# A change to a kernel

A Trainium2 kernel in raw Bass. Each change is traced through the code before it is run; then its result is given, and at the end why.

## The inputs

From the reference program:

~~~python
kernel_name = 'mk_gnn_preln_d2_gnn_r32_5d701c'
~~~

The reference program's inputs, by name, type and shape:

~~~text
x: float32 [3125, 160]
src: int32 [53125]
dst: int32 [53125]
edge_attr_16: float32 [53125, 16]
edge_attr_4: float32 [53125, 4]
node_vec1: float32 [3125, 1]
L0_gnn_gamma_s: float32 [64]
L0_gnn_beta_s: float32 [64]
L0_gnn_gamma_v: float32 [32]
L0_gnn_Ws_src: float32 [64, 64]
L0_gnn_Wv_src: float32 [32, 32]
L0_gnn_Ws_dst: float32 [64, 64]
L0_gnn_Wv_dst: float32 [32, 32]
L0_gnn_W_rbf: float32 [16, 224]
L0_gnn_W_alpha: float32 [96, 64]
L0_gnn_alpha_dot: float32 [1, 4, 16]
L0_gnn_Ws_val: float32 [96, 64]
L0_gnn_Wv_val: float32 [128, 32]
L0_gnn_Wg: float32 [64, 32]
L0_gnn_w2_ss: float32 [64]
L0_gnn_w2_sv: float32 [64]
L0_gnn_w2_vs: float32 [32]
L0_gnn_w2_vv0: float32 [32]
L0_gnn_w2_vv1: float32 [32]
L0_gnn_Ws_vlin: float32 [96, 64]
L0_gnn_Wv_vlin: float32 [128, 32]
L0_gnn_Wps: float32 [64, 64]
L0_gnn_Wpv: float32 [32, 32]
L1_gnn_wm000: float32 [64, 1, 64]
L1_gnn_wm011: float32 [64, 1, 32]
L1_gnn_wm101: float32 [32, 1, 32]
L1_gnn_wm110: float32 [32, 1, 64]
L1_gnn_lm0: float32 [64, 64]
L1_gnn_lm1: float32 [32, 32]
L1_gnn_wu000: float32 [64, 64, 64]
L1_gnn_wu011: float32 [64, 32, 32]
L1_gnn_wu101: float32 [32, 64, 32]
L1_gnn_wu110: float32 [32, 32, 64]
L1_gnn_lu0: float32 [64, 64]
L1_gnn_lu1: float32 [32, 32]
~~~

## The kernel

This version passes the check below. Parts that the changes do not touch are left out, as marked.

~~~python
from contextlib import ExitStack
import concourse.bass as bass
from concourse import mybir
F32 = mybir.dt.float32
BF16 = mybir.dt.bfloat16
I32 = mybir.dt.int32
ALU = mybir.AluOpType
ACT = mybir.ActivationFunctionType
AX = mybir.AxisListType
N, E = 3125, 53125
CS, CV = 64, 32
D = CS + 3 * CV
H = 4
# ... lines 14 to 17 left out
T = 4
# ... lines 19 to 28 left out
Q = 128
EP = 53248
GE = EP // (T * Q)
WE = T * Q
# ... lines 33 to 36 left out
Y_AT, R_AT, DST_AT, POS_AT, RANK_AT = 2, 6, 23, 24, 25
HI, LO = 49, 64
# ... lines 39 to 41 left out
O_BANK, F_BANK, L_BANK = 0, (1, 0, 1, 0), (5, 1, 0, 5, 0)
# ... lines 43 to 53 left out
        self.sem, self.per = sem, per
    def value(self, g, k=None):
        return g.number(self.per, self.per if k is None else k + 1)
class Ring:
    def __init__(self, sems, per):
        self.sems, self.per = sems, per
    def of(self, g):
        return self.sems[g.off % len(self.sems)]
    def value(self, g, k=None):
        n = len(self.sems)
        return g.i * (g.stride // n * self.per) + (g.off // n + 1) * self.per
class Group:
    def __init__(self, i, off, stride=2, end=G):
        self.i, self.off, self.stride, self.end = i, off, stride, end
        self.b = off % 2
    def back(self, n):
        return Group(self.i, self.off - n, self.stride, self.end)
    def ahead(self, n):
        return self.back(-n)
    def number(self, per, plus=0):
        return self.i * (self.stride * per) + (self.off * per + plus)
    def exists(self):
        return not (isinstance(self.i, int) and not 0 <= self.off < self.end)
def wait(eng, event, g, k=None):
    if not g.exists():
        return
    if isinstance(event, Ring):
        eng.wait_ge(event.of(g), event.value(g))
    else:
        eng.wait_ge(event.sem, event.value(g, k))
class Count:
    def __init__(self, sem, step=1):
        self.sem, self.step, self.n = sem, step, 0
    def __call__(self, ins):
        self.n += self.step
        ins.then_inc(self.sem, self.step)
        return self.n
    def wait(self, eng, n=None):
        eng.wait_ge(self.sem, self.n if n is None else n)
def build(nc, x, src, dst, edge4, edges, dst_at, w, out):
    ctx = ExitStack()
    with ctx:
# ... lines 96 to 99 left out
        def event(name, per=1):
# ... lines 101 to 109 left out
        in_order = dram("in_order", (EP, PAY))
        ranks = dram("ranks", (HI * LO,), I32)
# ... lines 112 to 114 left out
        ps = ctx.enter_context(nc.psum_tensor("ps", [128, 8, 512], F32))
        xs = sb("xs", [P, NT, D])
        hs = sb("hs", [P, NT, D])
        ident = sb("ident", [128, 128])
        before = sb("before", [128, 128])
        first_row = sb("first_row", [128, 128])
        places = sb("places", [128, 128])
        after = sb("after", [HI, HI])
# ... lines 123 to 127 left out
        cut = {"at": 0}
        def part(width, dt=F32):
            a = cut["at"]
            cut["at"] = a + width
            assert cut["at"] <= 42000, cut["at"]
            v = room[:, a:a + width]
            return v if dt == F32 else v.bitcast(dt)
# ... lines 135 to 170 left out
        local = [part(T * Q).rearrange("p (t e) -> p t e", t=T) for _ in range(2)]
# ... lines 172 to 179 left out
        b_step = part(128)[0:1]
        b_end = part(H * (TB + 1))[0:1].rearrange("p (h t) -> p h t", h=H)
        b_start = part(H * (TB + 1))[0:1].rearrange("p (h t) -> p h t", h=H)
        b_into = part(2 * H * TB)[0:1].rearrange("p (k c) -> p k c", k=2)
        b_rest = part(2 * H)[0:1].rearrange("p (k h) -> p k h", k=2)
        b_was = part(1)[0:1]
        b_carry = part(2 + H)
        b_max = part(128)
        b_rank0 = part(TB)
        b_prev0 = part(1)
        place = part(TB)
        hop = part(TB)
        rank0_i = part(TB, I32)
        edge_end = cut["at"]
        cut["at"] = w_at = max(node_end, edge_end)
        wl_all = part(5 * 128)
        wL = [wl_all[0:64, k * 128:(k + 1) * 128] for k in range(5)]
        wX0, wX4 = part(128), part(128)
        wV = [part(32) for _ in range(3)]
        wV4 = part(96)
        wG = part(96)
        wLr = part(H)
        wUg, wUs = part(UW), part(CS + CV)
        w2col = part(8)
        l0_end = cut["at"]
        hi, lo = part(GE * T), part(GE * T)
# ... lines 206 to 211 stand in the diff
        n_rank_i = part(LO, I32)[0:HI]
        sort_at = cut["at"]
        cut["at"] = 0
        s_pay = [part(T * PAY).rearrange("p (t c) -> p t c", t=T) for _ in range(4)]
        s_hi = [part(T * HI).rearrange("p (t c) -> p t c", t=T) for _ in range(2)]
        s_lo = [part(T * LO).rearrange("p (t c) -> p t c", t=T) for _ in range(2)]
        s_hiT = [part(WE)[0:HI] for _ in range(2)]
# ... lines 219 to 225 stand in the diff
        cleared = sem("cleared")
        weights_loaded = Count(sem("weights_loaded"), 16)
        dve_step, pool_step = sem("dve_step"), sem("pool_step")
        weights_scaled = sem("weights_scaled")
        var_ready, std_ready = sem("var_ready"), sem("std_ready")
        consts_made = sem("consts_made")
        nn_ready = sem("nn_ready")
        nn_taken, nodes_turned, turned_kept = event("nn_taken"), event("nodes_turned", 2), event("turned_kept", 2)
        projected, projection_kept = event("projected"), event("projection_kept")
        tables_stored = sem("tables_stored")
        settled = [sem("pool_settled"), sem("sync_settled"), sem("tensor_settled")]
        dst_loaded = sem("dst_loaded")
        many_made, many_added = event("many_made", 2), event("many_added")
        totals_made, offsets_made, base_made = sem("totals_made"), sem("offsets_made"), sem("base_made")
        def settle(eng, k):
            eng.sem_inc(settled[k], 1)
        def fold(ap):
            return ap.rearrange("(p t) c -> p (t c)", p=P)
        src_v, dst_v = src.rearrange("(p t) -> p t", p=P), dst.rearrange("(p t) -> p t", p=P)
        y_v = fold(edge4)
        def norm(dve, dv, raw, res, c, root, relu, stat, tmp, var_ready, std_ready):
            bc = lambda k: stat[:, k, :].unsqueeze(2).broadcast_to([P, NT, c])
            dv(nc.vector.tensor_reduce(stat[:, 0, :], raw, AX.X, ALU.add))
            dv.wait(dve)
# ... lines 250 to 255 left out
            dv(nc.vector.tensor_reduce(stat[:, 2, :], tmp[:, :, 0:c], AX.X, ALU.add))
# ... lines 257 to 286 left out
        def turn(pe, j, tile, taken, turned, kept):
# ... lines 288 to 290 left out
            nc.tensor.transpose(ps[:, b, 0:P], tile[b][:, 0:128], ident[0:P, 0:P]).then_inc(turned.sem, 1)
            nc.tensor.transpose(ps[0:32, b, 128:128 + P], tile[b][:, 128:D], ident[0:P, 0:P]).then_inc(turned.sem, 1)
        def keep_turned(act, j, left, right, turned, kept, used):
# ... lines 294 to 296 left out
            nc.scalar.activation(left[b][:, 0:P], ps[:, b, 0:P], ACT.Copy).then_inc(kept.sem, 1)
            nc.scalar.activation(right[b][0:32, 0:P], ps[0:32, b, 128:128 + P], ACT.Copy).then_inc(kept.sem, 1)
# ... lines 299 to 304 left out
        with nc.Block() as block:
            @block.sync
            def _(sp):
# ... lines 308 to 365 left out
                sp.dma_start(ranks.rearrange("(p c) -> p c", p=HI), n_rank_i).then_inc(tables_stored, 16)
# ... lines 367 to 372 left out
            def _(pool):
# ... lines 374 to 376 left out
                nc.gpsimd.memset(wB, 0.0).then_inc(cleared, 1)
                nc.gpsimd.memset(ident[:, :], 0.0).then_inc(pool_step, 1)
                nc.gpsimd.memset(before[:, :], 1.0).then_inc(pool_step, 1)
                nc.gpsimd.memset(first_row[:, :], 1.0).then_inc(pool_step, 1)
                nc.gpsimd.memset(after[:, :], 1.0).then_inc(pool_step, 1)
                nc.gpsimd.memset(zero_row, 0.0).then_inc(consts_made, 1)
                nc.gpsimd.iota(pcol_i[:, :], pattern=[[0, 1]], base=N, channel_multiplier=1).then_inc(pool_step, 1)
                nc.gpsimd.iota(prow_i[:, :], pattern=[[0, 1]], base=0, channel_multiplier=1).then_inc(pool_step, 1)
                pool.wait_ge(pool_step, 7)
                nc.gpsimd.tensor_copy(places[:, :], places_i).then_inc(consts_made, 1)
                nc.gpsimd.tensor_copy(pcol[:, :], pcol_i[:, :]).then_inc(consts_made, 1)
                nc.gpsimd.tensor_copy(prow[:, :], prow_i[:, :]).then_inc(consts_made, 1)
                nc.gpsimd.affine_select(out=ident[:, :], in_=ident[:, :], compare_op=ALU.not_equal, fill=1.0,
                                        base=0, pattern=[[-1, 128]], channel_multiplier=1).then_inc(consts_made, 1)
                nc.gpsimd.affine_select(out=before[:, :], in_=before[:, :], compare_op=ALU.is_gt, fill=0.0,
                                        base=0, pattern=[[-1, 128]], channel_multiplier=1).then_inc(consts_made, 1)
                nc.gpsimd.affine_select(out=first_row[:, :], in_=first_row[:, :], compare_op=ALU.is_equal, fill=0.0,
                                        base=0, pattern=[[0, 128]], channel_multiplier=1).then_inc(consts_made, 1)
                nc.gpsimd.affine_select(out=after[:, :], in_=after[:, :], compare_op=ALU.is_gt, fill=0.0,
                                        base=0, pattern=[[1, HI]], channel_multiplier=-1).then_inc(consts_made, 1)
                pool.wait_ge(nn_ready, 4)
                take_tiles(pool, n_tile, nn, nn_taken, nodes_turned)
            @block.vector
            def _(dve):
                dv = Count(dve_step)
                dve.wait_ge(dst_loaded, 16)
                dve.wait_ge(consts_made, 8)
                dv(nc.vector.tensor_scalar(cut_i, dst_i, 6, None, ALU.arith_shift_right))
                dv.wait(dve)
                dv(nc.vector.tensor_copy(hi, cut_i))
                dv.wait(dve)
                dv(nc.vector.tensor_scalar(cut_i, dst_i, 63, None, ALU.bitwise_and))
                dv.wait(dve)
                dv(nc.vector.tensor_copy(lo, cut_i))
                dv.wait(dve)
                def hots(c):
                    wait(dve, many_added, c.back(2))
                    v = many[c.b]
                    for o, at, n in ((v[:, 0:16 * HI], hi, HI), (v[:, 16 * HI:], lo, LO)):
                        nc.vector.tensor_tensor(o.rearrange("p (t c) -> p t c", t=16),
                                                at[:, bass.ds(c.number(16), 16)].unsqueeze(2).broadcast_to([Q, 16, n]),
                                                places[:, 0:n].unsqueeze(1).broadcast_to([Q, 16, n]),
                                                ALU.is_equal).then_inc(many_made.sem, 1)
# ... lines 420 to 426 stand in the diff
                for k, v in enumerate((n_hist, n_there)):
                    nc.vector.tensor_reduce(n_total[:, k:k + 1], v, AX.X, ALU.add).then_inc(totals_made, 1)
                    dv(nc.vector.tensor_tensor_scan(n_upto[:, k * LO:(k + 1) * LO], v, n_zero, 0.0, ALU.add, ALU.add))
                dve.wait_ge(offsets_made, 1)
                dv(nc.vector.tensor_copy(n_off, ps[0:HI, 5, 0:2]))
                dv.wait(dve)
                for k, v in enumerate((n_hist, n_there)):
# ... lines 434 to 439 stand in the diff
                nc.vector.tensor_scalar(n_rank, n_rank, float(NOWHERE), None, ALU.add).then_inc(base_made, 1)
                dve.wait_ge(base_made, 4)
                nc.vector.tensor_copy(n_rank_i, n_rank).then_inc(base_made, 1)
                dve.wait_ge(inputs_loaded, 64)
                norm(dve, dv, xs[:, :, :], hs[:, :, :], D, 1, True, stat, tmp, var_ready, std_ready)
                sn = stage[:, :, 0:CS]
                norm(dve, dv, hs[:, :, 0:CS], sn, CS, 2, False, stat, tmp, var_ready, std_ready)
                row = lambda a, b: gam[0:P, a:b].unsqueeze(1).broadcast_to([P, NT, b - a])
                dv(nc.vector.tensor_tensor(sn, sn, row(0, CS), ALU.mult))
                dv.wait(dve)
                nc.vector.tensor_tensor(nn[:, :, SC:SC + CS], sn, row(CS, 2 * CS), ALU.add).then_inc(nn_ready, 1)
                vec = hs[:, :, CS:D]
                dv(nc.vector.tensor_tensor(tmp[:, :, 0:3 * CV], vec, vec, ALU.mult))
                dv.wait(dve)
                dv(nc.vector.tensor_reduce(stat[:, 2, :], tmp[:, :, 0:3 * CV], AX.X, ALU.add))
                dv.wait(dve)
                nc.vector.tensor_scalar(stat[:, 3, :], stat[:, 2, :], 1.0 / CV, EPS, ALU.mult, ALU.add).then_inc(var_ready, 1)
                dve.wait_ge(std_ready, 3)
                dv(nc.vector.reciprocal(stat[:, 5, :], stat[:, 4, :]))
                dv.wait(dve)
                dv(nc.vector.tensor_tensor(tmp[:, :, 0:3 * CV], vec,
                                           stat[:, 5, :].unsqueeze(2).broadcast_to([P, NT, 3 * CV]), ALU.mult))
                dv.wait(dve)
                for o, i in to_rows(nn, tmp[:, :, 0:3 * CV]):
# ... lines 464 to 481 left out
                    for r, c, n, k, f in ((j, s_at, CS, 1, 0.5 * S3), (b, plus, CV, 2, 0.5 * S2), (a, minus, CV, 2, -0.5 * S2)):
                        mul(wUg[32 * r:32 * r + 32, at + c:at + c + n], w2col[32 * r:32 * r + 32, k:k + 1], f)
                for ins in sc:
                    ins.then_inc(weights_scaled, 1)
                dve.wait_ge(weights_scaled, len(sc))
            @block.scalar
            def _(act):
                for r in (1, 2, 3):
                    root_of(act, r)
                act.wait_ge(weights_loaded.sem, weights_loaded.n)
                def body(j, new, old):
                    g = j.back(1)
                    if new:
                        keep_turned(act, j, nA, nB, nodes_turned, turned_kept, projected)
                    if old:
                        wait(act, projected, g)
                        nc.scalar.activation(stage[:, bass.ds(g.number(1), 1), :], ps[0:P, 2 + g.b:3 + g.b, 0:2 * D],
                                             ACT.Copy).then_inc(projection_kept.sem, 1)
                node_steps(act, body)
            @block.tensor
            def _(pe):
                pe.wait_ge(consts_made, 8)
                def tally(c):
                    wait(pe, many_made, c)
                    v = many[c.b]
# ... lines 507 to 514 stand in the diff
                pe.wait_ge(totals_made, 2)
                nc.tensor.matmul(ps[0:HI, 5, 0:2], after[:, :], n_total, start=True, stop=True).then_inc(offsets_made, 1)
                pe.wait_ge(nn_ready, 4)
                pe.wait_ge(weights_loaded.sem, weights_loaded.n)
                def body(j, new, old):
                    g = j.back(1)
                    if new:
                        turn(pe, j, n_tile, nn_taken, nodes_turned, turned_kept)
                    if old:
                        wait(pe, turned_kept, g)
                        wait(pe, projection_kept, g.back(2))
                        o = ps[0:P, 2 + g.b, 0:2 * D]
                        nc.tensor.matmul(o, nA[g.b][:, 0:P], wA, start=True, stop=True)
                        for a in (V2, D + V2):
                            ins = nc.tensor.matmul(o[:, a:a + CV], nB[g.b][0:32, 0:P], wB[0:32, a:a + CV],
                                                   start=False, stop=True, skip_group_check=True)
                        ins.then_inc(projected.sem, 1)
                node_steps(pe, body)
        def sort_steps(eng, body):
            for j in range(8):
                body(Group(0, j, 4, GE))
            with eng.Fori(0, (GE - 12) // 4) as i:
                for u in range(4):
                    body(Group(i, u + 8, 4, GE))
            for j in range(GE - 4, GE):
                body(Group(0, j, 4, GE))
        sort_ctx = ExitStack()
        sort_sems = []
        def sort_sem(name):
            sort_sems.append(sort_ctx.enter_context(nc.semaphore(name)))
            return sort_sems[-1]
        def sort_event(name, per=1):
            return Event(sort_sem(name), per)
        def sort_ring(name, n, per):
            return Ring([sort_sem(f"{name}_{k}") for k in range(n)], per)
        pays_loaded, pays_placed = sort_ring("pays_loaded", 4, 16), sort_ring("pays_placed", 4, 16 * T)
# ... lines 551 to 557 stand in the diff
        with nc.Block() as block:
            @block.sync
            def _(sp):
                rows_v = edges.rearrange("(p c) w -> p (c w)", p=Q)
                def body(g):
                    wait(sp, pays_placed, g.back(4))
                    sp.dma_start(s_pay[g.off % 4].rearrange("p t c -> p (t c)"),
                                 rows_v[:, bass.ds(g.number(T * PAY), T * PAY)]).then_inc(pays_loaded.of(g), 16)
                sort_steps(sp, body)
            @block.gpsimd
            def _(pool):
                def body(g):
                    q = g.off % 4
                    wait(pool, pos_made, g)
                    settle(pool, 0)
                    for t in range(T):
                        nc.gpsimd.indirect_dma_start(in_order, bass.IndirectOffsetOnAxis(ap=s_pos[q][:, t:t + 1], axis=0),
                                                     s_pay[q][:, t, :], None).then_inc(pays_placed.of(g), 16)
                sort_steps(pool, body)
                for j in range(GE - 4, GE):
                    wait(pool, pays_placed, Group(0, j, 4, GE))
            @block.vector
            def _(dve):
                def hots(n):
                    b = n.b
                    wait(dve, looked_up, n.back(2))
                    wait(dve, picked, n.back(2))
                    for o, at, c in ((s_hi[b], hi, HI), (s_lo[b], lo, LO)):
                        nc.vector.tensor_tensor(o, at[:, bass.ds(n.number(T), T)].unsqueeze(2).broadcast_to([Q, T, c]),
                                                places[:, 0:c].unsqueeze(1).broadcast_to([Q, T, c]),
                                                ALU.is_equal).then_inc(hots_made.sem, 1)
                def earlier(j):
                    b, q = j.b, j.off % 4
                    wait(dve, pays_loaded, j)
                    wait(dve, dst_turned, j)
                    wait(dve, early_counted, j.back(2))
                    for t in range(T):
                        nc.vector.scalar_tensor_tensor(s_early[b][:, t, :], ps[:, b, t * Q:(t + 1) * Q],
                                                       s_pay[q][:, t, DST_AT:DST_AT + 1], before[:, :],
                                                       ALU.is_equal, ALU.mult).then_inc(early_seen.sem, 1)
                def find(j):
                    b, q = j.b, j.off % 4
                    wait(dve, looked_up, j)
                    wait(dve, found, j.back(2))
                    nc.vector.tensor_tensor(s_pick[b], ps[:, 5 + b, :].rearrange("p (t k c) -> p t k c", t=T, k=2),
                                            s_lo[b].unsqueeze(2).broadcast_to([Q, T, 2, LO]), ALU.mult).then_inc(picked.sem, 1)
                    wait(dve, picked, j)
                    nc.vector.tensor_reduce(s_pay[q][:, :, POS_AT:POS_AT + 2], s_pick[b], AX.X, ALU.add).then_inc(found.sem, 1)
                    wait(dve, found, j)
                    wait(dve, early_counted, j)
                    nc.vector.tensor_tensor(s_pos[q], s_pay[q][:, :, POS_AT], s_cnt[b], ALU.add).then_inc(pos_made.sem, 1)
                def body(j):
                    if j.ahead(1).exists():
                        hots(j.ahead(1))
                    earlier(j)
                    find(j)
                hots(Group(0, 0, 4, GE))
                sort_steps(dve, body)
# ... lines 616 to 636 stand in the diff
                        nc.scalar.activation(s_early[b][:, t, :], s_early[b][:, t, :], ACT.Copy,
                                             accum_out=s_cnt[b][:, t:t + 1]).then_inc(early_counted.sem, 1)
                sort_steps(act, body)
            @block.tensor
# ... lines 641 to 648 stand in the diff
                    wait(pe, pays_loaded, j)
                    wait(pe, early_seen, j.back(2))
                    for t in range(T):
                        ins = tr(ps[:, b, t * Q:(t + 1) * Q], s_pay[q][:, t, DST_AT:DST_AT + 1].broadcast_to([Q, Q]), ident[:, :])
                    ins.then_inc(dst_turned.sem, 1)
                    wait(pe, hots_made, j)
                    wait(pe, hi_kept, j.back(2))
                    settle(pe, 2)
# ... lines 657 to 670 stand in the diff
            @block.sync
            def _(sp):
                for v in sort_sems:
                    sp.sem_clear(v)
        sort_ctx.close()
        places_cleared = sem("places_cleared")
        edges_loaded = ring("edges_loaded", 4, 16)
        nodes_gathered = pair("nodes_gathered", 2 * T * 16)
        outer_built = event("outer_built")
        feat_added, feat_dup = event("feat_added"), event("feat_dup", 2)
        outer_turned, outer_kept = event("outer_turned"), event("outer_kept")
        f_turned, f_kept = event("f_turned", 4), event("f_kept", 4)
        l_made, prod_made = event("l_made", 5), event("prod_made", 5)
        x_made, v_made, xv_kept = event("x_made"), event("v_made"), event("xv_kept", 3)
        g_made, tg_made, sg_made = event("g_made"), event("tg_made"), event("sg_made", 2)
        gv_made = event("gv_made")
        lg_made, lg_kept = event("lg_made"), event("lg_kept", 2)
        us_made, u_made, zeroed = event("us_made"), event("u_made", T), event("zeroed")
        t0_made, comb, folded = event("t0_made", 4 * T), event("comb", 4 * T), event("folded")
        vx_made, local_made = event("vx_made", 5), event("local_made")
        sm_made, rows_kept = event("sm_made", T), event("rows_kept", T)
        rows_stored = sem("rows_stored")
        spread, spread_kept = event("spread"), event("spread_kept", 3)
        scanned = event("scanned", 3)
# ... lines 695 to 709 left out
        def halves(j):
            return j.exists(), j.back(1).exists()
# ... lines 712 to 719 left out
        def batch_of(j):
            s = Group(j.i, j.off // 8 - 1, 1, NBATCH)
            return s if j.off % 8 == 0 and s.exists() else None
        def batch_in(k):
            return Group(k.i, k.off // 8, 1, NBATCH)
        with nc.Block() as block:
            @block.sync
            def _(sp):
                def load(g):
                    q = g.off % 4
# ... lines 730 to 732 left out
                    sp.dma_start(e_pay[q], in_order[bass.ds(g.number(WE), WE), :].rearrange("(t p) c -> p t c", p=Q)
                                 ).then_inc(edges_loaded.of(g), 16)
                def store(k):
# ... lines 736 to 738 left out
                    u = k.off % 8
                    at = [sp.value_load(rank0_i[0:1, T * u + t:T * u + t + 1], min_val=0, max_val=N) for t in range(T)]
                    for t in range(T):
                        wait(sp, rows_kept, k, t)
                        settle(sp, 1)
                        if t or k.back(1).exists():
                            sp.wait_ge(rows_stored, k.number(16 * T, 16 * t))
                            settle(sp, 1)
                        sp.dma_start(sums[bass.ds(at[t], Q), :], rows[(T * u + t) % 8]).then_inc(rows_stored, 16)
                for g in range(3):
                    load(Group(0, g, 8, GE))
                def body(j):
                    n, k = j.ahead(3), j.back(LAG)
                    if n.exists():
                        load(n)
                    if k.exists():
# ... lines 755 to 758 left out
            def _(pool):
# ... lines 760 to 769 left out
                def gather(g):
                    b, q = g.b, g.off % 4
# ... lines 772 to 781 left out
                def body(j):
                    n = j.ahead(2)
                    if n.exists():
# ... lines 785 to 787 left out
            def _(dve):
                def radial(g):
                    b, q = g.b, g.off % 4
                    wait(dve, edges_loaded, g)
                    wait(dve, outer_turned, g.back(2))
                    nc.vector.tensor_tensor(outer[b].rearrange("p t (c r) -> p t c r", c=4),
                                            e_pay[q][:, :, R_AT:R_AT + NB].unsqueeze(2).broadcast_to([Q, T, 4, NB]),
                                            e_pay[q][:, :, Y_AT:Y_AT + 4].unsqueeze(3).broadcast_to([Q, T, 4, NB]),
# ... lines 796 to 803 left out
                def combine(g, t, c):
# ... lines 805 to 812 left out
                    h = ht[g.off % 8]
                    nc.vector.scalar_tensor_tensor(
                        h[:, t, at:at + n], ps[:, U_BANK[t], U_AT[c]:U_AT[c] + n],
                        e_pay[g.off % 4][:, t, Y_AT + c:Y_AT + c + 1], h[:, t, at:at + n],
# ... lines 817 to 822 left out
                def weigh(k):
                    b, u = k.b, k.off % 8
# ... lines 825 to 827 left out
                    for a, n in HEADS:
                        nc.vector.tensor_tensor(
                            vx[b][:, :, a:a + H * n].rearrange("p t (h a) -> p t h a", h=H),
                            ht[u][:, :, a:a + H * n].rearrange("p t (h a) -> p t h a", h=H),
                            e.unsqueeze(3).broadcast_to([Q, T, H, n]), ALU.mult).then_inc(vx_made.sem, 1)
                    nc.vector.tensor_copy(vx[b][:, :, D:SW], e).then_inc(vx_made.sem, 1)
                    wait(dve, place_made, batch_in(k))
                    nc.vector.tensor_tensor(local[b], places[:, :].unsqueeze(1).broadcast_to([Q, T, Q]),
                                            place[:, T * u:T * u + T].unsqueeze(2).broadcast_to([Q, T, Q]),
                                            ALU.is_equal).then_inc(local_made.sem, 1)
                def scan_tiles(s):
                    wait(dve, spread_kept, s)
                    wait(dve, fin_step, s.back(1))
                    nc.vector.tensor_tensor(b_gap[:, 1:Q], b_rank[:, 0:Q - 1], b_rank[:, 1:Q], ALU.subtract).then_inc(scanned.sem, 1)
                    wait(dve, scanned, s, 0)
                    nc.vector.tensor_tensor_scan(b_fore, b_gap[:, 0:Q], b_logit, LOW, ALU.add, ALU.max).then_inc(scanned.sem, 1)
                    nc.vector.tensor_tensor_scan(b_back[:, ::-1], b_gap[:, Q:0:-1], b_logit[:, ::-1], LOW, ALU.add, ALU.max
                                                 ).then_inc(scanned.sem, 1)
                def scan_batch(s):
                    fore, back, lead, tail = (b_row[:, 128 * k:128 * k + 128] for k in range(4))
                    heads = lambda v: v.rearrange("p (h t) -> p h t", h=H)
                    step = lambda ins: ins.then_inc(row_step.sem, 1)
# ... lines 850 to 879 left out
                def maxima(s):
                    wait(dve, carry_kept, s)
                    wait(dve, ends_turned, s)
                    nc.vector.tensor_tensor_scan(b_fore, b_gap[:, 0:Q], b_logit, b_carry[:, 0:1], ALU.add, ALU.max).then_inc(fin_step.sem, 1)
                    nc.vector.tensor_tensor_scan(b_back[:, ::-1], b_gap[:, Q:0:-1], b_logit[:, ::-1], b_carry[:, 1:2],
# ... lines 885 to 895 left out
                def next_rows(s, k):
                    step = lambda ins: ins.then_inc(late_step.sem, 1)
# ... lines 898 to 906 left out
                    for a, n in HEADS + ((D, 1),):
                        step(nc.vector.tensor_tensor(row_kept[:, a:a + H * n].rearrange("p (h a) -> p h a", h=H),
                                                     rows[7][:, a:a + H * n].rearrange("p (h a) -> p h a", h=H),
                                                     b_carry[:, 2:2 + H].unsqueeze(2).broadcast_to([Q, H, n]), ALU.mult))
                    if k.exists():
                        dve.wait_ge(rows_stored, k.number(16 * T, 16 * T))
                    step(nc.vector.tensor_copy(rank0_i, b_rank0))
                def body(j):
# ... lines 915 to 918 left out
                    if k.exists():
# ... lines 920 to 923 left out
                    if old:
                        wait(dve, vx_made, g.back(8))
                        nc.vector.memset(ht[g.off % 8][:, :, V0:V0 + 2 * CV], 0.0).then_inc(zeroed.sem, 1)
# ... lines 927 to 937 left out
                    if old:
# ... lines 939 to 941 left out
                        v = ht[g.off % 8][:, :, V0:V0 + 2 * CV]
                        nc.vector.tensor_tensor(v, v, ht[g.off % 8][:, :, D:HW], ALU.add).then_inc(folded.sem, 1)
# ... lines 944 to 946 left out
                    if n.exists():
# ... lines 948 to 962 left out
            def _(act):
                def keep(out_, in_, ev, scale=1.0):
                    nc.scalar.activation(out_, in_, ACT.Copy, scale=scale).then_inc(ev.sem, 1)
# ... lines 966 to 970 left out
                def keep_row(k, t):
                    if not k.exists():
                        return
                    u = k.off % 8
                    wait(act, sm_made, k, t)
                    if k.back(2).exists():
# ... lines 977 to 981 left out
                def body(j):
# ... lines 983 to 1001 left out
                    if old:
                        wait(act, vx_made, g.back(8))
                        wait(act, us_made, g)
                        h = ht[g.off % 8]
                        for t in range(T):
                            for c, to, at, n in ((0, SC, 0, CS), (1, D, CS, CV), (2, D + CV, CS, CV), (3, V2, CS, CV)):
                                nc.scalar.activation(h[:, t, to:to + n], ps[:, 2, t * 96 + at:t * 96 + at + n], ACT.Copy,
                                                     scale=e_pay[g.off % 4][:, t, Y_AT + c:Y_AT + c + 1]).then_inc(t0_made.sem, 1)
# ... lines 1010 to 1033 left out
                    if new:
# ... lines 1035 to 1040 left out
                        u = j.off % 8
                        keep(logit[:, :, T * u:T * u + T], ps[:, 2, 0:T * H].rearrange("p (t h) -> p h t", t=T), lg_kept)
                        keep(ranks_of[:, :, T * u:T * u + T],
                             e_pay[j.off % 4][:, :, RANK_AT].unsqueeze(1).broadcast_to([Q, H, T]), lg_kept)
                        wait(act, sg_made, j, 0)
                        nc.scalar.activation(sg[64:128, :], sg[64:128, :], ACT.Copy, bias=1.0).then_inc(sg_made.sem, 1)
# ... lines 1047 to 1053 left out
                    if j.ahead(1).exists():
# ... lines 1055 to 1058 left out
            def _(pe):
                tr = nc.tensor.transpose
                mm = nc.tensor.matmul
                def weights_of(j, k):
                    if k == 0:
                        wait(pe, gv_made, j.back(1))
                    elif k < 3:
# ... lines 1066 to 1068 left out
                    mm(ps[:, L_BANK[k], :], wL[k], oT, start=True, stop=True).then_inc(l_made.sem, 1)
                def scalars_terms(g):
                    wait(pe, sg_made, g)
                    wait(pe, lg_kept, g, 0)
                    for t in range(T):
                        ins = mm(ps[:, 2, t * 96:(t + 1) * 96], sg[:, t * Q:(t + 1) * Q], wUs, start=True, stop=True)
                    ins.then_inc(us_made.sem, 1)
                def vectors_terms(g, t):
# ... lines 1077 to 1081 left out
                    mm(ps[:, U_BANK[t], 0:UW], gv[:, t * Q:(t + 1) * Q], wUg[0:96, :], start=True, stop=True).then_inc(u_made.sem, 1)
                def sum_rows(k, t):
                    if not k.exists():
                        return
                    n = T * (k.off % 8) + t
# ... lines 1087 to 1093 left out
                    mm(ps[:, 7, 0:SW], local[k.b][:, t, :], vx[k.b][:, t, :], start=True, stop=True)
                    mm(ps[0:1, 7, 0:SW], hop[:, n:n + 1], rows[(n - 1) % 8] if n else row_kept, start=False, stop=True,
                       skip_group_check=True).then_inc(sm_made.sem, 1)
                def body(j):
                    new, old = halves(j)
                    g, k, s = j.back(1), j.back(LAG), batch_of(j)
                    if new:
# ... lines 1101 to 1103 left out
                        for t in range(T):
                            ins = tr(ps[0:64, O_BANK, t * Q:(t + 1) * Q], outer[j.b][:, t, :], ident[:, :])
                        ins.then_inc(outer_turned.sem, 1)
                    if s:
                        wait(pe, tg_made, g)
                        wait(pe, lg_kept, g)
                        tr(ps[:, 6, 0:128], logit_all, ident[:, :])
                        tr(ps[:, 6, 128:256], rank_all, ident[:, :])
                        mm(ps[:, 6, 256:256 + TB], first_row[:, :], rank, start=True, stop=True).then_inc(spread.sem, 1)
                    if new:
                        wait(pe, feat_added, j)
                        for p, a in enumerate((0, 32, 64, 128)):
# ... lines 1116 to 1121 left out
                            elif p > 1:
# ... lines 1123 to 1125 left out
                            for t in range(T):
                                ins = tr(ps[:, F_BANK[p], t * Q:(t + 1) * Q], feat[:, t, a:a + 128], ident[:, :])
                            ins.then_inc(f_turned.sem, 1)
# ... lines 1129 to 1144 left out
                    if s:
                        wait(pe, spread_kept, s)
                        wait(pe, scanned, s)
                        for p, col in enumerate((b_fore[:, Q - 1:Q], b_back[:, 0:1], b_rank[:, 0:1], b_rank[:, Q - 1:Q])):
                            ins = tr(ps[0:1, 6, 128 * p:128 * p + 128], col, ident[:, :])
                        ins.then_inc(ends_turned.sem, 1)
# ... lines 1151 to 1154 left out
                    if new:
                        wait(pe, t0_made, g)
                        wait(pe, prod_made, j)
                        mm(ps[:, 2, :], wX0, prod[0], start=True, stop=False)
                        mm(ps[:, 2, :], wX4, prod[4], start=False, stop=True).then_inc(x_made.sem, 1)
                        mm(ps[0:96, 5, :], wV4, prod[4], start=True, stop=True)
                        for p in range(3):
                            ins = mm(ps[32 * p:32 * p + 32, 5, :], wV[p], prod[1 + p], start=False, stop=True,
                                     skip_group_check=True)
                        ins.then_inc(v_made.sem, 1)
                    if s:
# ... lines 1166 to 1168 left out
                        for p in range(2):
                            mm(ps[:, 6, p:p + 1], b_into[:, p], first_row[0:1, 0:1], start=True, stop=True)
                        mm(ps[:, 6, 2:2 + H], first_row[0:1, :], b_rest[:, 1], start=True, stop=True).then_inc(carried.sem, 1)
                    if new:
# ... lines 1173 to 1176 left out
                        mm(ps[0:96, 6, :], wG[64:128, :], xv[64:128, :], start=True, stop=True).then_inc(g_made.sem, 1)
                        wait(pe, xv_kept, j)
                        for t in range(T):
                            ins = mm(ps[:, 2, t * H:(t + 1) * H], rl[:, t * Q:(t + 1) * Q], wLr, start=True, stop=True)
                        ins.then_inc(lg_made.sem, 1)
                    sum_rows(k, 3)
                    if s:
                        wait(pe, ex_ready, s)
                        wait(pe, rows_kept, k)
                        tr(ps[:, 7, 0:128], b_max, ident[:, :]).then_inc(ex_turned.sem, 1)
# ... lines 1187 to 1215 left out
        with nc.Block() as block:
# ... lines 1217 to 1304 left out
            def _(act):
# ... lines 1306 to 1312 left out
                def keep_projections(j, new, old):
# ... lines 1314 to 1316 left out
                    if old:
                        wait(act, proj_made, g)
                        wait(act, proj_stored, g.back(2))
                        nc.scalar.activation(stage3[:, g.b, 0:320], ps[0:P, 4 + 2 * g.b, 0:320], ACT.Copy).then_inc(proj_kept.sem, 1)
                        nc.scalar.activation(stage3[:, g.b, 320:PW], ps[0:P, 5 + 2 * g.b, 0:PW - 320], ACT.Copy
# ... lines 1322 to 1324 left out
            def _(pe):
                pe.wait_ge(agg_ready, 1)
                pe.wait_ge(weights3_loaded.sem, weights3_loaded.n)
                def output(j, new, old):
# ... lines 1329 to 1331 left out
                    if old:
# ... lines 1333 to 1336 left out
                        nc.tensor.matmul(o[:, D - CV:D], aB[g.b][0:32, 0:P], wPv[0:32, D - CV:D], start=False, stop=True,
                                         skip_group_check=True).then_inc(out_made.sem, 1)
# ... lines 1339 to 1342 left out
                def projections(j, new, old):
# ... lines 1344 to 1346 left out
                    if old:
                        wait(pe, h1_kept, g)
                        wait(pe, proj_kept, g.back(2))
                        for k, (a, e, thirds) in enumerate(((0, 320, ((P_ONE + D - CV, CV), (P_DIST + D - CV, CV))),
# ... lines 1351 to 1353 left out
                            for c, n in thirds:
                                last = nc.tensor.matmul(o[:, c - a:c - a + n], aB[g.b][0:32, 0:P], wMB[0:32, c:c + n],
                                                        start=False, stop=True, skip_group_check=True)
# ... lines 1357 to 1379 left out
        with nc.Block() as block:
            @block.sync
            def _(sp):
                def load(g):
# ... lines 1384 to 1390 left out
                    last = isinstance(g.i, int) and g.off == G - 1
# ... lines 1392 to 1440 left out
            def _(dve):
# ... lines 1442 to 1447 left out
                def masks(j):
# ... lines 1449 to 1462 left out
                    nc.vector.tensor_reduce(m_cnt, m_early, AX.X, ALU.add).then_inc(m_counted.sem, 1)
# ... lines 1464 to 1503 left out
            def _(pe):
                def body(j):
                    new, old = halves(j)
                    if new:
                        wait(pe, m_copied, j)
                        wait(pe, m_masked, j.back(2))
                        for t in range(T):
                            ins = nc.tensor.transpose(ps[0:P, j.b, t * P:(t + 1) * P],
                                                      m_src_f[j.b][:, t:t + 1].broadcast_to([P, P]), ident[0:P, 0:P])
                        ins.then_inc(m_turned.sem, 1)
                    if old:
# ... lines 1515 to 1518 left out
                        for t in range(T):
                            if t % 2 == 0:
                                wait(pe, m_kept, g.back(2), t // 2)
                            ins = nc.tensor.matmul(ps[0:P, 2 + 2 * b + t // 2, (t % 2) * D:(t % 2 + 1) * D],
                                                   m_same[b][:, t, :], m_edge[b][:, t, :], start=True, stop=True)
                            if t % 2:
                                ins.then_inc(m_summed.sem, 1)
                steps(pe, body)
            @block.scalar
            def _(act):
                def body(j):
# ... lines 1530 to 1534 left out
                    for k in range(2):
                        wait(act, m_summed, g, k)
                        nc.scalar.activation(m_msg[g.b][:, 2 * k:2 * k + 2, :],
                                             ps[0:P, 2 + 2 * g.b + k, 0:2 * D].rearrange("p (t c) -> p t c", t=2),
                                             ACT.Copy).then_inc(m_kept.sem, 1)
# ... lines 1540 to 1584 left out
        with nc.Block() as block:
# ... lines 1586 to 1623 left out
            def _(dve):
# ... lines 1625 to 1656 left out
                def total(j, k):
                    wait(dve, z_halved, j, k)
                    nc.vector.tensor_reduce(slots[:, bass.ds(j.number(1), 1), k, :],
                                            zbuf[k % 2][:, 0:YW // 2].rearrange("p (s w) -> p w s", w=CV).unsqueeze(1),
                                            AX.X, ALU.add).then_inc(z_summed.sem, 1)
                def body(j):
                    q000(j, 0)
                    if j.back(1).exists():
# ... lines 1665 to 1693 left out
            def _(act):
                nc.scalar.activation(x0a0[:, :, 0:CS], hs[:, :, 0:CS], ACT.Copy).then_inc(x_copied, 1)
                v = hs[:, :, CS:D].rearrange("p j (c k) -> p k j c", k=3)
                for k in range(3):
                    nc.scalar.activation(x1[:, :, k * CV:(k + 1) * CV], v[:, k], ACT.Copy).then_inc(x_copied, 1)
                for r in (0, 64):
                    nc.scalar.activation(both[r:r + CS, :], ident[r:r + CS, r:r + CS], ACT.Copy).then_inc(both_made, 1)
# ... lines 1701 to 1704 left out
                def keep(out_, in_, ev):
                    nc.scalar.activation(out_, in_, ACT.Copy).then_inc(ev.sem, 1)
# ... lines 1707 to 1731 left out
            def _(pe):
# ... lines 1733 to 1735 left out
                def turn_quad(j, k):
# ... lines 1737 to 1744 left out
                    for c in range(4):
                        at = 128 * (4 * k + c)
                        ins = nc.tensor.transpose(ps[:, 4 + k % 2, c * P:(c + 1) * P], q[:, at:at + 128], ident[0:P, 0:P])
                    ins.then_inc(q_turned.sem, 1)
                def add_quad(j, k):
# ... lines 1750 to 1752 left out
                    for c in range(4):
                        n, r = 4 * k + c, CS * (c % 2)
                        ins = nc.tensor.matmul(ps[r:r + CS, 6, 0:P], wQ[:, n * CS:(n + 1) * CS], qT[k % 3][:, c * P:(c + 1) * P],
                                               start=(n < 2), stop=True, skip_group_check=True)
                    ins.then_inc(q_used.sem, 1)
                def body(j):
                    wait(pe, tile_kept, j.back(1))
                    wait(pe, tile_taken, j)
                    nc.tensor.transpose(ps[:, 7, 0:P], cat_tile, ident[0:P, 0:P]).then_inc(cat_turned.sem, 1)
                    nc.tensor.transpose(ps[0:96, 7, 128:128 + P], x1_tile, ident[0:P, 0:P]).then_inc(cat_turned.sem, 1)
                    wait(pe, cat_kept, j)
                    wait(pe, z_made, j.back(1))
                    for k in range(YW // 512):
                        ins = nc.tensor.matmul(ps[0:P, k, :], catT, wY[:, 512 * k:512 * (k + 1)], start=True, stop=True)
                    ins.then_inc(y_made.sem, 1)
# ... lines 1768 to 1776 left out
                    nc.tensor.matmul(o[:, 0:CS], sumT, both, start=False, stop=True, skip_group_check=True).then_inc(tile_made.sem, 1)
# ... lines 1778 to 1784 left out
def kernel(**inputs):
# ... lines 1786 to 1807 left out
    args += [laid_out("edges", edges), laid_out("dst_at", at.reshape(Q, GE * T))]
# ... lines 1809 to 1813 left out
~~~

## The check

Each version is built for the chip and then run in the instruction-level simulator with its race detector on. The run must end, and the outputs must be finite and agree with the reference within bounds. A version can fail by a data race, a semaphore race, a deadlock, NaN or inf, wrong values, a read of memory that it has not written, or a refusal by the build. The simulator fills memory that was never written with NaN and refuses most reads of bytes that still belong to an earlier tile.

## Change 1, to the kernel above

~~~diff
--- before.py
+++ after.py
@@ -206,6 +206,8 @@
         dst_i, cut_i = part(GE * T, I32), part(GE * T, I32)
         many = [part(16 * (HI + LO) // 2, BF16) for _ in range(2)]
         n_hist, n_there, n_upto, n_zero = part(LO)[0:HI], part(LO)[0:HI], part(2 * LO)[0:HI], part(LO)[0:HI]
+        n_each = part(T * LO)[0:HI].rearrange("p (t c) -> p t c", t=T)
+        n_start = part(T * LO)[0:HI].rearrange("p (t c) -> p t c", t=T)
         n_total, n_base = part(2)[0:HI], part(2 * LO)[0:HI]
         n_off = part(2)[0:HI]
         n_rank = part(LO)[0:HI]
@@ -219,7 +221,7 @@
         s_early = [part(WE).rearrange("p (t e) -> p t e", t=T) for _ in range(2)]
         s_cnt = [part(T) for _ in range(2)]
         s_pick = [part(T * 2 * LO).rearrange("p (t k c) -> p t k c", t=T, k=2) for _ in range(2)]
-        s_snap = [part(2 * LO)[0:HI] for _ in range(8)]
+        s_snap = [part(T * 2 * LO)[0:HI].rearrange("p (t c) -> p t c", t=T) for _ in range(2)]
         s_pos = [part(T, I32) for _ in range(4)]
         assert cut["at"] <= w_at
         inputs_loaded = sem("inputs_loaded")
@@ -420,7 +422,9 @@
                 chunks(dve, hots)
                 dve.wait_ge(many_added.sem, GE * T // 16)
                 dv(nc.vector.memset(n_zero, 0.0))
-                dv(nc.vector.tensor_copy(n_hist, ps[0:HI, 4, 0:LO]))
+                dv(nc.vector.tensor_copy(n_each, ps[0:HI, 4, 0:T * LO].rearrange("p (t c) -> p t c", t=T)))
+                dv.wait(dve)
+                dv(nc.vector.tensor_reduce(n_hist, n_each.rearrange("p t c -> p c t"), AX.X, ALU.add))
                 dv.wait(dve)
                 dv(nc.vector.tensor_scalar(n_there, n_hist, 0.5, None, ALU.is_gt))
                 dv.wait(dve)
@@ -434,6 +438,11 @@
                     nc.vector.scalar_tensor_tensor(n_base[:, k * LO:(k + 1) * LO], n_upto[:, k * LO:(k + 1) * LO],
                                                    n_off[:, k:k + 1], v, ALU.add, ALU.subtract).then_inc(base_made, 1)
                 dve.wait_ge(base_made, 2)
+                dv(nc.vector.tensor_copy(n_start[:, 0, :], n_base[:, 0:LO]))
+                for t in range(1, T):
+                    dv.wait(dve)
+                    dv(nc.vector.tensor_tensor(n_start[:, t, :], n_start[:, t - 1, :], n_each[:, t - 1, :], ALU.add))
+                dv.wait(dve)
                 nc.vector.scalar_tensor_tensor(n_rank, n_base[:, LO:2 * LO], -float(NOWHERE), n_there,
                                                ALU.add, ALU.mult).then_inc(base_made, 1)
                 dve.wait_ge(base_made, 3)
@@ -507,8 +516,8 @@
                     oh = v[:, 0:16 * HI].rearrange("p (t c) -> p t c", t=16)
                     ol = v[:, 16 * HI:].rearrange("p (t c) -> p t c", t=16)
                     for t in range(16):
-                        begin = isinstance(c.i, int) and c.off == 0 and t == 0
-                        ins = nc.tensor.matmul(ps[0:HI, 4, 0:LO], oh[:, t, :], ol[:, t, :], start=begin, stop=True,
+                        begin = isinstance(c.i, int) and c.off == 0 and t < T
+                        ins = nc.tensor.matmul(ps[0:HI, 4, LO * (t % T):LO * (t % T + 1)], oh[:, t, :], ol[:, t, :], start=begin, stop=True,
                                                skip_group_check=True)
                     ins.then_inc(many_added.sem, 1)
                 chunks(pe, tally)
@@ -551,7 +560,7 @@
         counts_set = sort_sem("counts_set")
         hots_made = sort_event("hots_made", 2)
         dst_turned, hi_turned, hi_kept = sort_event("dst_turned"), sort_event("hi_turned"), sort_event("hi_kept")
-        counted, snapped = sort_event("counted", T), sort_event("snapped", T)
+        counted, snapped = sort_event("counted"), sort_event("snapped")
         looked_up = sort_event("looked_up", T)
         early_seen, early_counted = sort_event("early_seen", T), sort_event("early_counted", T)
         picked, found, pos_made = sort_event("picked"), sort_event("found"), sort_event("pos_made")
@@ -616,21 +625,18 @@
             @block.scalar
             def _(act):
                 for k in range(8):
-                    nc.scalar.activation(s_snap[k][:, LO:2 * LO], n_base[:, LO:2 * LO], ACT.Copy).then_inc(counts_set, 1)
+                    nc.scalar.activation(s_snap[k // T][:, k % T, LO:2 * LO], n_base[:, LO:2 * LO], ACT.Copy).then_inc(counts_set, 1)
                 def body(j):
                     b = j.b
                     wait(act, hi_turned, j)
                     wait(act, looked_up, j.back(2))
                     nc.scalar.activation(s_hiT[b], ps[0:HI, 2 + b, :], ACT.Copy).then_inc(hi_kept.sem, 1)
-                    for t in range(T):
-                        if t:
-                            wait(act, counted, j, t - 1)
-                        elif j.back(1).exists():
-                            wait(act, counted, j.back(1))
-                        else:
-                            act.wait_ge(counts_set, 9)
-                        wait(act, looked_up, j.back(2), t)
-                        nc.scalar.activation(s_snap[T * b + t][:, 0:LO], ps[0:HI, 4, 0:LO], ACT.Copy).then_inc(snapped.sem, 1)
+                    if j.back(1).exists():
+                        wait(act, counted, j.back(1))
+                    else:
+                        act.wait_ge(counts_set, 9)
+                    nc.scalar.activation(s_snap[b][:, :, 0:LO], ps[0:HI, 4, 0:T * LO].rearrange("p (t c) -> p t c", t=T),
+                                         ACT.Copy).then_inc(snapped.sem, 1)
                     wait(act, pos_made, j.back(2))
                     for t in range(T):
                         wait(act, early_seen, j, t)
@@ -641,8 +647,8 @@
             def _(pe):
                 tr = nc.tensor.transpose
                 mm = nc.tensor.matmul
-                tally = ps[0:HI, 4, 0:LO]
-                mm(tally, ident[0:HI, 0:HI], n_base[:, 0:LO], start=True, stop=True).then_inc(counts_set, 1)
+                tally = ps[0:HI, 4, 0:T * LO]
+                mm(tally, ident[0:HI, 0:HI], n_start.rearrange("p t c -> p (t c)"), start=True, stop=True).then_inc(counts_set, 1)
                 pe.wait_ge(counts_set, 9)
                 def body(j):
                     b, q = j.b, j.off % 4
@@ -657,14 +663,15 @@
                     for t in range(T):
                         ins = tr(ps[0:HI, 2 + b, t * Q:(t + 1) * Q], s_hi[b][:, t, :], ident[:, :])
                     ins.then_inc(hi_turned.sem, 1)
+                    wait(pe, snapped, j)
                     for t in range(T):
-                        wait(pe, snapped, j, t)
-                        mm(tally, s_hi[b][:, t, :], s_lo[b][:, t, :], start=False, stop=True,
-                           skip_group_check=True).then_inc(counted.sem, 1)
-                        if t == 0:
-                            wait(pe, hi_kept, j)
-                            wait(pe, picked, j.back(2))
-                        mm(ps[:, 5 + b, 2 * LO * t:2 * LO * (t + 1)], s_hiT[b][:, t * Q:(t + 1) * Q], s_snap[T * b + t],
+                        ins = mm(tally[:, LO * t:LO * (t + 1)], s_hi[b][:, t, :], s_lo[b][:, t, :], start=False, stop=True,
+                                 skip_group_check=True)
+                    ins.then_inc(counted.sem, 1)
+                    wait(pe, hi_kept, j)
+                    wait(pe, picked, j.back(2))
+                    for t in range(T):
+                        mm(ps[:, 5 + b, 2 * LO * t:2 * LO * (t + 1)], s_hiT[b][:, t * Q:(t + 1) * Q], s_snap[b][:, t, :],
                            start=True, stop=True).then_inc(looked_up.sem, 1)
                 sort_steps(pe, body)
         with nc.Block() as block:
~~~

### Trace

1. Hunks in order.
- Two SBUF parts, `n_each` and `n_start`, are added, each [49, 4, 64].
- `s_snap` goes from eight [49, 128] parts to two [49, 4, 128].
- `n_hist` now comes from four column blocks of bank 4, copied to `n_each` and reduced.
- `n_start` is built from `n_base` and `n_each`.
- `tally` in the first block writes `LO * (t % T)` columns of bank 4, with `start=begin` for `t < T`.
- `counted` and `snapped` drop from 4 to 1 per group.
- ScalarE takes one snapshot of 256 columns per group.
- The sort's seed matmul covers 256 columns. The PE does four counts, one `counted`, then four lookups.

2. Space. The two new parts add 512 words. `s_snap` stays at 8·128 = 2·512 = 1024 words. The layout total cannot be formed because lines are left out, and the growth is small.

3. New DVE operations. `n_each` is copied from PSUM as fp32, [49, 4, 64]: one PSUM input, legal. `dv.wait` precedes the `tensor_reduce` over the view `p c t`, whose partitions remain in dim 0. `n_start[:, 0]` is copied after `dve.wait_ge(base_made, 2)`, so `n_base` is complete. Each `n_start[:, t]` add follows a `dv.wait`, as does the code after the loop. No same-engine read-after-write is left without a wait.

4. Is the four-slot scheme sound if the counts are right? Slot t of a bin begins at base plus the totals of slots 0..t-1. A group's column t then adds its own earlier counts. Columns are numbered 4·group + t in the sort and 16·chunk + t in the tally. Since 16 is a multiple of 4, `t % T` names the same slot in both. Positions would be unique, so the scheme depends on exact `n_each`.

5. The first tally by hand. GE = 53248/512 = 104, so there are 416 columns and 26 chunks. In chunk 0, `begin` is true for t = 0, 1, 2 and 3:
- t=0: start, columns 0–63 overwritten, bits set there.
- t=1: start, columns 64–127.
- t=2: start, columns 128–191.
- t=3: start, columns 192–255.
- t=4: `start=False`, columns 0–63 again.

Do the four starts leave each other alone? All write `ps[0:HI, 4, ...]`: partitions 0–48, so quadrants 0 and 1 of bank 4. The Trainium skill's PSUM page says a matmul with `first_mm` clears the written-bits over the whole 2 KiB bank in the quadrants written, whichever columns it writes. It leaves the data, and a matmul without the flag overwrites where the bit is clear.

6. Applying that rule: after t=3, only columns 192–255 have bits set. At t=4 the bits of columns 0–63 are clear, so column 4's counts replace column 0's. At t=5 column 1's counts are lost, and at t=6 column 2's. At t=7 the bits are set, so column 3 and column 7 add. From t=8 through the last chunk everything adds, because `begin` is false. `skip_group_check=True` is set, so the group check is bypassed. The old code started only at t=0 and covered one region, so it lost nothing.

7. Size of the loss: 3 columns × 128 edges = 384 counts. `n_hist` sums to 52864 in place of 53248. Every scan over `n_hist` yields bases that drift low by up to 384.

8. Effect on the scatter. `s_pos` is the snapshot's start plus `s_cnt`, and the sort still places all 53248 rows. A slot whose total is too small overlaps the next slot or the next bin. Total positions then span about 52864 rows, with repeats. About 384 rows of `in_order` never receive a row, most of them at the top. The repeated targets come from indirect DMAs not ordered among themselves within four groups. The passing code already leaves those scatters unordered, and whether the race detector resolves individual rows is not shown.

9. Reading the result. `load` takes `in_order[bass.ds(g.number(WE), WE), :]` for every group. With 104 groups the last one covers rows 52736–53247, including the unwritten tail. Any earlier fill of `in_order` would have to be in the omitted lines; none is printed. Unwritten DRAM holds NaN, so this load meets NaN in the `R_AT`, `Y_AT` and rank columns.

10. The sort block's seed. `mm(tally, ident..., n_start..., start=True)` covers all 256 columns at once, so all their bits are set and the later `start=False` counts add. Output is 256 fp32 = 1 KiB, inside bank 4. The fault of step 5 does not recur here.

11. Removed waits. The per-t `wait(act, looked_up, j.back(2), t)` is gone, but `wait(act, looked_up, j.back(2))` earlier in the body asks for all four increments, so `s_snap[b]` is free. ScalarE reads bank 4 after `counted` of j-1, or after `counts_set` 9 (8 copies plus the seed) for group 0. The PE's counts wait on `snapped` j. Reader and writer of bank 4 alternate.

12. PE lookups. `hi_kept` j precedes reads of `s_hiT[b]`; `picked` j-2 precedes writes to bank 5+b; `snapped` j precedes reads of `s_snap[b]`. `s_hi` is overwritten only after `looked_up` of n-2, and counts precede lookups on the PE, whose matmuls complete in order. No cycle: `snapped` j needs `counted` j-1, which needs `snapped` j-1. `Event` values follow the new `per` of 1 on both ends.

13. Weighing. The ordering of the sort pipeline closes. The certain fault is the four bank-wide starts in the tally, which lose 384 counts on every schedule. The forecast is duplicated places and unwritten rows of `in_order`, whose NaN fill the load meets. Finite wrong values would follow if a hidden line prefilled `in_order`; a race report on the duplicate rows is possible but less certain.

Verdict before the run: it produces NaN or inf (chance of passing: 12 in 100).

### Result

The version failed with a data race.

~~~text
RaceCondition: Single-core race (core 0)
WRITE(in_order) without proper synchronization with prior op WRITE(in_order) that updates pays_placed_0 to 32, but this WRITE only waited on pays_placed_0 >= 0. Both are SDMA packets (numbered per (queue, engine) ring, over the whole run, in the order their producers registered them): prior is packet #1 on SWDGE queue 0 (qPoolDynamic) engine 12; current is packet #4 on SWDGE queue 0 (qPoolDynamic) engine 12: same ring (engine 12), but no packet from #1 up to (not including) #4 carries DMB or WB, and a bit on the later packet itself orders nothing before it. Remedy: DMB or WB on the earlier pac [cut]
Prior Instruction I-689 :  PL DMACopy out=[dt.float32@in_order_set:[[26, 53248], [1, 26]]] in=[dt.float32@room_set+26:[[42000, 128], [1, 26]], dt.int32@room_set+5425:[[42000, 128], [1, 1]], R[Pool_last_index_687]] queue=qPoolDynamic mode=Copy oob_is_err=True cce_op=AluOpType.bypass single_packet=False ant_dge_precooked=False  update:S[pays_placed_0]+=16
Current Instruction I-700 :  PL DMACopy out=[dt.float32@in_order_set:[[26, 53248], [1, 26]]] in=[dt.float32@room_set+104:[[42000, 128], [1, 26]], dt.int32@room_set+5428:[[42000, 128], [1, 1]], R[Pool_last_index_698]] queue=qPoolDynamic mode=Copy oob_is_err=True cce_op=AluOpType.bypass single_packet=False ant_dge_precooked=False  update:S[pays_placed_1]+=16
~~~

## Trying a fix

Steps 5 and 6 found it: later starts clear earlier blocks' written-bits, so slot totals and bases fall short. Step 8's repeated places are the message: I-689 takes group 0's tile 1 (pays_placed_0), I-700 group 1's tile 0 (pays_placed_1), and both packets #1 and #4 write in_order.

~~~diff
--- before.py
+++ after.py
@@ -517,5 +517,5 @@
                     ol = v[:, 16 * HI:].rearrange("p (t c) -> p t c", t=16)
                     for t in range(16):
-                        begin = isinstance(c.i, int) and c.off == 0 and t < T
+                        begin = isinstance(c.i, int) and c.off == 0 and t == 0
                         ins = nc.tensor.matmul(ps[0:HI, 4, LO * (t % T):LO * (t % T + 1)], oh[:, t, :], ol[:, t, :], start=begin, stop=True,
                                                skip_group_check=True)
~~~

The start at t = 0 clears the bits of the whole bank for partitions 0 to 48. Tiles 1 to 3 then find their blocks' bits clear and overwrite; tiles 4 onwards add. All 53248 rows are counted, so slots tile each bin and no place repeats. No wait, count or space total changes. A left-out line or a later fault that the race hid is the remaining risk; the regrouped snapshot waits look closed. Chance of passing: 92 in 100.

The patched version passed the check.

The run confirms that one start per bank suffices: no place repeats, and the outputs agree with the reference. The patched version was not run on a chip. The patch cures the fault, keeps the four-slot scheme and adds no wait. One slip in the forecast: "for partitions 0 to 48" understates the clear, which takes both written quadrants whole, partitions 0 to 63. No other printed place needs mending.

## Why change 1 failed

The rule is the Trainium skill's PSUM page: a `first_mm` matmul clears the written-bits over the whole bank in the quadrants written, whichever columns it names. Before the change nothing ordered neighbouring groups' scatters either; exact counts gave every edge its own row. A chip would be harmed: the bank-wide clear is measured on trn2, and two edges scattered whole to one row cannot both survive there, in whichever order the DMAs land.

The trace in hindsight. Steps 5 to 8 reached the cause. Step 8 went wrong at its end: "whether the race detector resolves individual rows is not shown". The printed code shows it. The kernel before the change issues the same `indirect_dma_start(in_order, ...)` calls, four per group, with no wait between them and, between neighbouring groups, none for the earlier group's scatters to land, and it passes the race detector. A detector that went by the whole tensor would have refused it.

Step 13 then ranked the NaN first, calling the race "less certain". The order of events says otherwise: the scatters run in the sort block, while `load` reads `in_order` only in a later block, so a repeated row meets the checker before any unwritten row is loaded.

The NaN path of step 9 was not reached: the simulator stopped earlier. The patched version does not have that fault, since exact counts leave no row empty.

To carry over. When one accumulation region in a PSUM bank is split into column blocks whose sums are open at once, give `start=True` only to the first matmul issued in that bank and quadrant. A later start there does no harm once no block has counts still to add to its sum. If lost counts give repeated scatter rows, check whether unordered scatters already passed the detector, and rank their race ahead of later reads.
